# A change to a kernel

A Trainium2 kernel in raw Bass. Each change is traced through the code before it is run; then its result is given, and at the end why.

## The inputs

From the reference program:

~~~python
kernel_name = 'mk_recurrent_d2_jaxref_r4_4890a3'
~~~

The reference program's inputs, by name, type and shape:

~~~text
L0_attn_x: float32 [4, 1024, 512]
L0_attn_Wqkv: float32 [512, 1536]
L0_attn_bqkv: float32 [1536]
L0_attn_Wout: float32 [512, 512]
L0_attn_bout: float32 [512]
L0_attn_slopes: float32 [16]
L0_ffn_w_fc: float32 [2048, 512]
L0_ffn_w_proj: float32 [512, 2048]
L1_attn_wq: float32 [512, 512]
L1_attn_wk: float32 [512, 512]
L1_attn_wv: float32 [512, 512]
L1_attn_wo: float32 [512, 512]
L1_ffn_wq_gate: int32 [1408, 512]
L1_ffn_s_gate: float32 [1408]
L1_ffn_wq_up: int32 [1408, 512]
L1_ffn_s_up: float32 [1408]
L1_ffn_wq_down: int32 [512, 1408]
L1_ffn_s_down: float32 [512]
~~~

## The kernel

This version passes the check below. Parts that the changes do not touch are left out, as marked.

~~~python
import concourse.bass as bass
from concourse import mybir
from contextlib import ExitStack
F32 = mybir.dt.float32
F32R = mybir.dt.float32r
I32 = mybir.dt.int32
BF16 = mybir.dt.bfloat16
ALU = mybir.AluOpType
ACT = mybir.ActivationFunctionType
AX = mybir.AxisListType
P = 128
BATCH, SEQ, DIM, HEADS = 4, 1024, 512, 16
# ... lines 13 to 15 left out
CPB = SEQ // P
KD = DIM // P
HPG = P // HD
# ... lines 19 to 23 left out
def need(eng, sem, count):
    if isinstance(count, int) and count <= 0:
        return
    eng.wait_ge(sem, count)
def live(c, n):
    return not isinstance(c, int) or 0 <= c < n
def ticks(eng, first, loop_from, loop_to, last, tick):
    for t in range(first, loop_from):
# ... lines 32 to 46 left out
def two_pass(pe, out, a_hi, a_lo, w, ks, first, last):
    for k in ks:
        for n, a in enumerate((a_hi, a_lo)):
            mm = pe.matmul(out, a(k), w(k), start=(first and k == ks[0] and n == 0),
                           stop=(last and k == ks[-1] and n == 1))
    return mm
def cap(count, most):
    return min(count, most) if isinstance(count, int) else count
def layer0_attention(nc, x, Wqkv, bqkv, Wout, bout, slopes, s_out, w_fcT, w_projT, sums_out, stage, gamma_w):
# ... lines 56 to 59 left out
    with ExitStack() as ctx:
        sb = lambda name, shape, dt=F32: ctx.enter_context(nc.sbuf_tensor(f"l0_attn_{name}", shape, dt))
        sem = lambda name: ctx.enter_context(nc.semaphore(f"l0_attn_{name}"))
# ... lines 63 to 100 left out
        ps = lambda name, shape: ctx.enter_context(nc.psum_tensor(f"l0_attn_{name}", shape, F32))
# ... lines 102 to 134 left out
        def pieces_of(t, first, per_tick):
            return [n for n in range(per_tick * (t - first), per_tick * (t - first + 1)) if 0 <= n < 2 * PIECES]
# ... lines 137 to 245 left out
        def _(act):
# ... lines 247 to 253 left out
            def split(k):
                act.wait_ge(raw_in[k], 16)
                act.activation(wq_hi[:, k, :], raw_q[:, k, :], ACT.Copy).then_inc(w_hi_made, 1)
# ... lines 257 to 265 left out
            def tick(t, p):
                if t == -1:
                    split(0)
                    split(1)
                if t == 0:
                    split(2)
                    split(3)
# ... lines 273 to 307 left out
        def _(dve):
            def split(k):
                dve.wait_ge(w_hi_made, k + 1)
                dve.tensor_tensor(wq_lo[:, k, :], raw_q[:, k, :], fp32(wq_hi[:, k, :]), ALU.subtract).then_inc(w_lo_made, 1)
# ... lines 312 to 318 left out
            def tick(t, p):
                if isinstance(t, int) and t == -1:
                    split(0)
                    split(1)
                if isinstance(t, int) and t == 0:
                    split(2)
                    split(3)
                    dve.wait_ge(bias_in, 32)
                if isinstance(t, int) and t == 1:
# ... lines 328 to 331 left out
                if isinstance(t, int) and t == 0:
# ... lines 333 to 379 left out
                if live(c, CHUNKS):
                    need(dve, upd_done, c + 1)
                    kp = keep[:, bass.ds(c, 1)] if not isinstance(c, int) else keep[:, c:c + 1]
# ... lines 383 to 397 left out
        def _(pe):
            def turn(bank, src, done):
# ... lines 400 to 407 left out
            def tick(t, p):
                q = (p + 1) % 2
                if isinstance(t, int) and t == -1:
                    pe.wait_ge(made, 4)
                if isinstance(t, int) and t == 0:
                    pe.wait_ge(w_lo_made, KD)
                if isinstance(t, int) and t == 2:
# ... lines 415 to 421 left out
                if live(c, CHUNKS):
                    need(pe, masked_ready, HPG * (c - 1) + HPG)
                    need(pe, qkv_ready, 3 * c + 1)
                    turn(ps_qt, qkv[q][:, 0:DIM], qt_turned)
                    need(pe, qkv_ready, 3 * c + 2)
                    turn(ps_kt, qkv[q][:, DIM:2 * DIM], kt_turned)
# ... lines 428 to 431 left out
                if live(c, CHUNKS):
                    need(pe, s_ready, t - 2)
                    need(pe, xn_ready, c + 1)
                    turn(ps_x, xn[q], x_turned)
# ... lines 436 to 480 left out
def layer0_ffn(nc, x, s_in, stage, gamma_w, x1_out, xt_out, wqkvT, x_tiles, w_tile):
# ... lines 482 to 486 left out
    with ExitStack() as ctx:
        sb = lambda name, shape, dt=F32: ctx.enter_context(nc.sbuf_tensor(f"l0_ffn_{name}", shape, dt))
        sem = lambda name: ctx.enter_context(nc.semaphore(f"l0_ffn_{name}"))
# ... lines 490 to 502 left out
        small = lambda first, count: [w_tile[:, KD * FC + DIM * (first + i):KD * FC + DIM * (first + i + 1)].rearrange("p (k n) -> p k n", k=KD) for i in range(count)]
# ... lines 504 to 519 left out
        ps = lambda name, shape: ctx.enter_context(nc.psum_tensor(f"l0_ffn_{name}", shape, F32))
# ... lines 521 to 546 left out
        def _(sp):
# ... lines 548 to 556 left out
            def tick(t, p):
                if isinstance(t, int) and t == CHUNKS:
# ... lines 559 to 583 left out
        def _(pool):
# ... lines 585 to 597 left out
            def tick(t, p):
                if isinstance(t, int) and t == -1:
# ... lines 600 to 638 left out
        def _(act):
# ... lines 640 to 649 left out
            def tick(t, p):
# ... lines 651 to 663 left out
                for n in range(NF):
                    if live(t, CHUNKS):
# ... lines 666 to 670 left out
                        if isinstance(t, int) and t == 0 and n < 2:
# ... lines 672 to 682 left out
                if live(t, CHUNKS):
                    need(act, quant_h, G_N * t + G_SUM)
                    need(act, h_turned, NF * (t - 1))
                    if isinstance(t, int) and t == 0:
# ... lines 687 to 691 left out
                if isinstance(t, int) and t == CHUNKS + 1:
# ... lines 693 to 696 left out
        def _(dve):
# ... lines 698 to 704 left out
            def tick(t, p):
# ... lines 706 to 786 left out
                if isinstance(t, int) and t == CHUNKS + 1:
# ... lines 788 to 791 left out
        def _(pe):
            def turn(bank, src, done):
# ... lines 794 to 796 left out
            def tick(t, p):
                if isinstance(t, int) and t == -1:
                    pe.wait_ge(made, CONSTANTS)
                if isinstance(t, int) and t == 0:
                    pe.wait_ge(fc_expanded, KD)
                if isinstance(t, int) and t == 2:
                    pe.wait_ge(proj_expanded, KD)
                for n in range(NF):
# ... lines 805 to 811 left out
                    if live(c, CHUNKS):
                        need(pe, quant_h, G_N * c + G_CODES)
                        need(pe, ht_lo_ready, NF * c + n - 1)
                        turn(ps_turn[n % 2], hc[p][:, DIM * n:DIM * n + DIM], h_turned)
                c = t + 1
                if live(c, CHUNKS):
                    need(pe, ln_b, B_N * c + B_CODES)
                    need(pe, xt1_lo_ready, t - 3)
                    turn(ps_turn_x, codes[1 - p], c_turned)
# ... lines 821 to 829 left out
                if live(c, CHUNKS):
# ... lines 831 to 833 left out
                    turn(ps_turn_x, xn1[1 - p], f_turned)
            ticks(pe, *sched, tick)
def layer1_attention(nc, xt_in, wqkvT, rope_cos, rope_sin, yt_out, den_out, woT, gateT, upT, x_tiles, w_tile, wo_hi, wo_lo, stage):
    NT = BATCH * GROUPS
    G3 = 3 * P
    QB = SEQ // DIM
    STEPS = QB * CPB
    RING = 4
    XTS = 4
    PAIR = HPG // 2
    TURNS = CPB // 2
    SUMS = 2
    PER_SUM = CPB // SUMS
    ADDS = HPG // PAIR * (CPB - SUMS)
    R = HD // 2
    with ExitStack() as ctx:
        sb = lambda name, shape, dt=F32: ctx.enter_context(nc.sbuf_tensor(f"l1_attn_{name}", shape, dt))
        sem = lambda name: ctx.enter_context(nc.semaphore(f"l1_attn_{name}"))
        w_hi, w_lo = (w_tile[:, KD * 3 * DIM * i:KD * 3 * DIM * (i + 1)].rearrange("p (g k n) -> p k g n", k=KD, g=GROUPS) for i in range(2))
        cos_t, sin_t = sb("cos_t", [P, CPB, R]), sb("sin_t", [P, CPB, R])
        ident, ones = sb("ident", [P, P]), sb("ones", [P, HD])
        pick_max = sb("pick_max", [P, P], F32R)
        two = lambda name, shape, dt=F32: [sb(f"{name}{i}", shape, dt) for i in range(2)]
        minus_max = sb("minus_max", [P, CPB, P])
        xt = [x_tiles[:, i, :, :, :] for i in range(XTS)]
        x_tok = [sb(f"x_tok{i}", [P, 2, P]) for i in range(4)]
        swapped = sb("swapped", [P, 2 * HPG, R])
        qk_hi, qk_lo = ([w[:, :, :].rearrange("p (a c) n -> p a (c n)", a=2), sb(f"qk_{n}", [P, 2, SEQ], F32R)] for n, w in (("hi", wo_hi), ("lo", wo_lo)))
        ffn_raw = two("ffn_raw", [P, HID], I32)
        max_t = two("max_t", [P, DIM], F32R)
        v = two("v", [P, CPB, P])
        maxima = two("maxima", [P, CPB, HPG, 2])
        probs = [stage[:, HPG * DIM * i:HPG * DIM * (i + 1)].rearrange("p (h n) -> p h n", h=HPG) for i in range(RING)]
        summed = [[sb(f"summed{qb}_{i}", [P, HPG, DIM]) for i in range(SUMS)] for qb in range(QB)]
        y_sb, den_sb = two("y_sb", [P, DIM]), two("den_sb", [P, DIM])
        ps = lambda name, shape: ctx.enter_context(nc.psum_tensor(f"l1_attn_{name}", shape, F32))
        ps_sc = ps("ps_sc", [P, HPG, DIM])
        ps_max = ps("ps_max", [P, PAIR, DIM])
        ps_prep = ps("ps_prep", [P, 4, P])
        ps_y = ps("ps_y", [P, DIM])
        xt_ld = [sem(f"xt_ld{i}") for i in range(XTS)]
        y_den_stored = [sem(f"y_den_stored{i}") for i in range(QB)]
        proj_done, rope_step, proj_read = sem("proj_done"), sem("rope_step"), sem("proj_read")
        qk_turned, hi_ready, lo_ready = sem("qk_turned"), sem("hi_ready"), sem("lo_ready")
        max_done, max_read, max_ready = sem("max_done"), sem("max_read"), sem("max_ready")
        max_turned, max_t_ready = sem("max_turned"), sem("max_t_ready")
        score_done, exp_done, pv_done, added = sem("score_done"), sem("exp_done"), sem("pv_done"), sem("added")
        den_done, den_read, y_copied = sem("den_done"), sem("den_read"), sem("y_copied")
        later_in = sem("later_in")
        made, tabs_in, w_hi_made, others_made = sem("made"), sem("tabs_in"), sem("w_hi_made"), sem("others_made")
        CONSTANTS = 5 + HPG
        added_late, raw_ld, ffn_made, wo_hi_made = sem("added_late"), [sem(f"raw_ld{i}") for i in range(2)], sem("ffn_made"), sem("wo_hi_made")
        block = ctx.enter_context(nc.Block())
        def raw(g):
            tile = (summed[1][0], summed[1][1], summed[0][1])[g - 1]
            return tile[:, :, :].rearrange("p h n -> p (h n)")[:, 0:KD * G3].rearrange("p (k n) -> p k n", k=KD)
        EVENTS = {0: ("turn", 1, 3), 2: ("den", 2, 0), 4: ("turn", 0, 0), 6: ("max", 1, 0),
# ... lines 891 to 904 stand in the diff
                    return {"proj": (proj_read, CPB * m + i + 1), "turn": (lo_ready, TURNS * m + i + 1),
                            "max": (max_t_ready, QB * m + i + 1), "den": (den_read, QB * m + i + 1)}[kind]
        HALF = CPB // 2
        MAXIMA = ([(j, hp, 0) for j in range(HALF) for hp in range(PAIR)]
                  + [(j, hp, 0) for j in range(HALF, HALF + 2) for hp in range(PAIR)]
# ... lines 910 to 919 stand in the diff
            return (t - 2, 1, s) if s < CPB else (t - 1, 0, s - CPB)
        def quad_index(m, qb, kt):
            return STEPS * m + CPB * qb + kt
        def adds_with(m, qb, kt):
            r = max(kt % PER_SUM, 1)
            return ADDS * (QB * m + qb) + PAIR * ((PER_SUM - 1) * (kt // PER_SUM) + r)
        def shared(m):
            return isinstance(m, int) and m == NT - 1
        def shared_adds(qb, kt):
            return ADDS // PAIR * qb + (PER_SUM - 1) * (kt // PER_SUM) + max(kt % PER_SUM, 1)
        FFN_PIECES = 2 * KD + 2
        def ffn_matrix(n):
            return w_tile[:, HID * n:HID * (n + 1)] if n < 2 * KD else None
        def ffn_piece_at(t, s):
            if not isinstance(t, int) or t < NT:
                return None
            n = STEPS * (t - NT) + s - 12
            return n if 0 <= n < FFN_PIECES else None
        def parity(p, back):
            return (p + back) % 2
        def steps_of(t):
            return range(CPB if isinstance(t, int) and t == 1 else 0, STEPS)
        prep_banks = [ps_prep[:, :, :], ps_y[:, :].rearrange("p (a n) -> p a n", n=P), ps_sc[:, 3, :].rearrange("p (a n) -> p a n", n=P)]
        turn_bank = ps_sc[:, 2, :].rearrange("p (a n) -> p a n", n=P)
# ... lines 944 to 950 stand in the diff
            def load(m, c):
                if live(m, NT):
                    b = c % XTS
                    src = m % BATCH * CPB + c
                    need(sp, proj_done, CPB * m + c - XTS + 1)
                    sp.dma_start(fp32(xt[b][:, :, :, :]).rearrange("p h k n -> p (h k n)"),
                                 xt_in[src if isinstance(m, int) else sp.snap(src)]).then_inc(xt_ld[b], 16)
            def store(m, qb, ready, tile, out):
                if live(m, NT):
                    four = CPB // QB
                    at, grp = m % BATCH * CPB + qb * four, m // BATCH
                    if not isinstance(m, int):
                        at, grp = sp.snap(at), sp.snap(grp)
                    need(sp, ready, QB * m + qb + 1)
                    sp.dma_start(out[bass.ds(at, four), :, bass.ds(grp, 1), :].rearrange("c p a n -> p c (a n)"),
                                 tile[qb][:, :].rearrange("p (c n) -> p c n", n=P)).then_inc(y_den_stored[qb], 16)
            def prologue():
                w_in = wqkvT.rearrange("(k p) g n -> p k g n", p=P)
                for c in range(XTS, CPB):
                    load(0, c)
                for g in range(1, GROUPS):
                    sp.dma_start(raw(g), w_in[:, :, g, :]).then_inc(later_in, 16)
                    load(1, g - 1)
                load(1, 3)
            def load_raw(n):
                need(sp, ffn_made, n - 1)
                if n < 2 * KD:
                    source = (gateT, upT)[n // KD].rearrange("(k p) n -> p k n", p=P)[:, n % KD, :]
                    sp.dma_start(ffn_raw[n % 2][:, :], source).then_inc(raw_ld[n % 2], 16)
                else:
                    k = 2 * (n - 2 * KD)
                    sp.dma_start(ffn_raw[n % 2][:, 0:2 * DIM].bitcast(F32).rearrange("p (k n) -> p k n", k=2),
                                 woT.rearrange("(k p) n -> p k n", p=P)[:, k:k + 2, :]).then_inc(raw_ld[n % 2], 16)
            def load_ahead():
                need(sp, proj_done, CPB * NT)
                for c in range(CHUNKS // CPB):
                    sp.dma_start(fp32(x_tiles[:, c, :, :, :]).rearrange("p h k n -> p (h k n)"), xt_in[c]).then_inc(xt_ld[c], 16)
            def tick(t, p):
                late = isinstance(t, int) and t >= NT
                early = isinstance(t, int) and t == 1
                if not early:
                    load(t, 0)
# ... lines 993 to 1002 left out
                    load_raw(6)
                    load_raw(7)
                store(t - 2, 0, den_read, den_sb, den_out)
                if late and t == NT + 1:
                    load_raw(8)
                    load_raw(9)
                load(t, 4)
                load(t, 5)
                load(t, 6)
                store(t - 2, 1, y_copied, y_sb, yt_out)
                load(t, 7)
                store(t - 2, 1, den_read, den_sb, den_out)
                if late and t == NT:
                    for n in range(2, 6):
                        load_raw(n)
            prologue()
            ticks(sp, *sched, tick)
            for b in range(2):
                sp.wait_ge(y_den_stored[b], 32 * NT)
            for b in range(XTS):
                sp.wait_ge(xt_ld[b], 16 * (CPB // XTS) * NT)
        @block.scalar
        def _(act):
            def projected(m, c, b, bank):
                need(act, rope_step, 4 * (CPB * m + c) + 4)
                need(act, qk_turned, TURNS * m + c // 2 - 1)
                act.activation(x_tok[c % 4][:, :, :], bank[:, 0:2, :], ACT.Copy)
                need(act, pv_done, STEPS * (m - 2) + CPB + c + 1)
                act.activation(v[b][:, c, :], bank[:, 2, :], ACT.Copy).then_inc(proj_read, 1)
            def turned(m, i, b, bank):
                need(act, qk_turned, TURNS * m + i + 1)
                act.activation(qk_hi[b][:, :, 2 * P * i:2 * P * i + 2 * P], bank.rearrange("p (a c) n -> p a (c n)", a=2), ACT.Copy).then_inc(hi_ready, 1)
            def max_copied(m, i, bank):
                need(act, max_turned, QB * m + i + 1)
                act.activation(max_t[i][:, :], bank.rearrange("p a n -> p (a n)"), ACT.Copy).then_inc(max_t_ready, 1)
            def split(g):
                for k in (0, 2):
                    act.activation(w_hi[:, k:k + 2, g, :], raw(g)[:, k:k + 2, :], ACT.Copy).then_inc(w_hi_made, 1)
            def prologue():
                act.dma_start(cos_t[:, :, :], rope_cos.rearrange("(c p) f -> p c f", p=P)).then_inc(tabs_in, 16)
                act.dma_start(sin_t[:, :, :], rope_sin.rearrange("(c p) f -> p c f", p=P)).then_inc(tabs_in, 16)
                for i in range(TURNS - 1):
                    for c in ((0, 1, 2), (3, 4), (5, 6))[i]:
# ... lines 1046 to 1061 stand in the diff
                    m, qb, kt = quad(t, s)
                    if live(m, NT):
                        n = quad_index(m, qb, kt)
                        need(act, pv_done, n - RING + 1)
                        if not isinstance(m, int) or n >= RING:
                            if shared(m) and (qb or kt >= RING):
                                qb_was, kt_was = (CPB * qb + kt - RING) // CPB, (kt - RING) % CPB
                                need(act, added, ADDS * QB * m + shared_adds(qb_was, kt_was))
                                need(act, added_late, shared_adds(qb_was, kt_was))
                            elif qb == 0 and kt < RING:
                                need(act, added, adds_with(m - 1, 1, kt + RING))
                            else:
                                need(act, added, adds_with(m, (CPB * qb + kt - RING) // CPB, (kt - RING) % CPB))
                        for i in range(HPG // PAIR):
                            need(act, score_done, n + 1)
                            hs = slice(PAIR * i, PAIR * i + PAIR)
                            act.activation(probs[kt % RING][:, hs, :], ps_sc[:, hs, :], ACT.Exp, scale=ATT_SCALE).then_inc(exp_done, 1)
                    e = event(t, s)
                    if e:
                        kind, m, i = e
                        if kind == "proj":
                            projected(m, i, p, ps_prep[:, :, :])
                        elif kind == "turn":
                            turned(m, i, parity(p, EVENTS[s][1]), ps_prep[:, :, :])
                        elif kind == "max":
                            max_copied(m, i, ps_prep[:, :, :])
                        else:
                            need(act, den_done, QB * m + i + 1)
                            need(act, y_den_stored[i], 32 * m)
                            act.activation(den_sb[i][:, :], ps_prep[:, :, :].rearrange("p a n -> p (a n)"), ACT.Copy).then_inc(den_read, 1)
                    if kt_of(s) == 0:
                        m, qb = (t - 2, 0) if s == 0 else (t - 2, 1)
                        if live(m, NT):
                            need(act, pv_done, quad_index(m, qb, CPB - 1) + 1)
                            need(act, y_den_stored[qb], 32 * m)
                            act.activation(y_sb[qb][:, :], ps_y[:, :], ACT.Copy).then_inc(y_copied, 1)
            def kt_of(s):
                return s % CPB
            prologue()
            ticks(act, *sched, tick)
        @block.gpsimd
        def _(pool):
# ... lines 1104 to 1113 left out
                    pool.memset(fp32(pick_max[HD * h:HD * h + 1, :]), 1.0).then_inc(made, 1)
            def remainders():
                for g in range(1, GROUPS):
                    for k in (0, 2):
                        pool.wait_ge(w_hi_made, 2 * (g - 1) + k // 2 + 1)
                        pool.tensor_tensor(w_lo[:, k:k + 2, g, :], raw(g)[:, k:k + 2, :], fp32(w_hi[:, k:k + 2, g, :]), ALU.subtract).then_inc(others_made, 1)
                pool.wait_ge(others_made, 2 * (GROUPS - 1))
            def tick(t, p):
                for s in steps_of(t):
                    m, qb, kt = quad(t, s)
                    if live(m, NT) and kt % PER_SUM:
                        total = summed[qb][kt // PER_SUM]
                        n = quad_index(m, qb, kt)
                        for i in range(1 if shared(m) else HPG // PAIR):
                            hs = slice(PAIR * i, PAIR * i + PAIR)
                            need(pool, exp_done, 2 * n + i + 1)
                            if kt % PER_SUM > 1:
                                need(pool, added, ADDS * QB * m + shared_adds(qb, kt - 1) if shared(m) else adds_with(m, qb, kt - 1) - PAIR + i + 1)
                                old = total
                            else:
                                need(pool, den_done, QB * (m - 1) + qb + 1)
                                old = probs[(kt - 1) % RING]
                            pool.tensor_tensor(total[:, hs, :], old[:, hs, :], probs[kt % RING][:, hs, :], ALU.add).then_inc(added, 1)
            constants()
            remainders()
            ticks(pool, *sched, tick)
        @block.vector
        def _(dve):
            def rope(m, c, bank):
                n = CPB * m + c
                x = bank[:, 0:2, :].rearrange("p a (h d) -> p (a h) d", d=HD)
                tab = lambda t, lo, hi: t[:, c, lo:hi].rearrange("p (a f) -> p a f", a=1).to_broadcast([P, 2 * HPG, hi - lo])
                need(dve, proj_done, n + 1)
                dve.tensor_tensor(swapped[:, :, 0:R // 2], x[:, :, R // 2:R], tab(sin_t, 0, R // 2), ALU.mult).then_inc(rope_step, 1)
                dve.tensor_tensor(swapped[:, :, R // 2:R], x[:, :, 0:R // 2], tab(sin_t, R // 2, R), ALU.mult).then_inc(rope_step, 1)
                need(dve, rope_step, 4 * n + 2)
                dve.tensor_tensor(x[:, :, 0:R], x[:, :, 0:R], tab(cos_t, 0, R), ALU.mult).then_inc(rope_step, 1)
                need(dve, rope_step, 4 * n + 3)
                dve.tensor_tensor(x[:, :, 0:R], x[:, :, 0:R], swapped[:, :, :], ALU.add).then_inc(rope_step, 1)
            def low(m, b, i, bank):
                cols = slice(2 * P * i, 2 * P * i + 2 * P)
                need(dve, hi_ready, TURNS * m + i + 1)
# ... lines 1156 to 1166 stand in the diff
                    dve.tensor_reduce(minus_max[:, js, 0:P:HD], maxima[b][:, js, :, :], AX.X, ALU.max, negate=True).then_inc(max_ready, 1)
            def prologue():
                def maxima_of(first, end):
                    for i in range(first, end):
                        maximum(0, 0, i, early_pair(i))
                def early_rope(m, c):
                    need(dve, rope_step, 4 * (CPB * m + c))
                    rope(m, c, early_bank(m, c))
                dve.wait_ge(tabs_in, 32)
                early_rope(0, 0)
                early_rope(0, 1)
                early_rope(0, 2)
                low(0, 0, 0, turn_bank)
                early_rope(0, 3)
                early_rope(0, 4)
                low(0, 0, 1, turn_bank)
                early_rope(0, 5)
# ... lines 1184 to 1205 stand in the diff
                need(dve, exp_done, 2 * quad_index(m, qb, kt) + 2)
                if kt % PER_SUM > 1:
                    need(dve, added_late, shared_adds(qb, kt - 1))
                    old = total
                else:
                    need(dve, den_done, QB * (m - 1) + qb + 1)
                    old = probs[(kt - 1) % RING]
                dve.tensor_tensor(total[:, hs, :], old[:, hs, :], probs[kt % RING][:, hs, :], ALU.add).then_inc(added_late, 1)
            def ffn_piece(n):
                dve.wait_ge(raw_ld[n % 2], 16 * (n // 2 + 1))
                if n == 0:
                    dve.wait_ge(proj_done, CPB * NT)
                if n < 2 * KD:
                    dve.tensor_scalar(ffn_matrix(n), ffn_raw[n % 2][:, :], ZERO_POINT, None, ALU.subtract).then_inc(ffn_made, 1)
                else:
                    k, tile = 2 * (n - 2 * KD), ffn_raw[n % 2][:, 0:2 * DIM].bitcast(F32).rearrange("p (k n) -> p k n", k=2)
                    dve.wait_ge(score_done, quad_index(NT - 2, 1, CPB - 1) + 1)
                    dve.tensor_copy(wo_hi[:, k:k + 2, :], tile).then_inc(wo_hi_made, 1)
                    dve.wait_ge(wo_hi_made, k // 2 + 1)
                    dve.tensor_tensor(wo_lo[:, k:k + 2, :], tile, fp32(wo_hi[:, k:k + 2, :]), ALU.subtract).then_inc(ffn_made, 1)
            def tick(t, p):
                for s in steps_of(t):
                    todo = [(m, parity(p, back), i) for m, back, i in maxes(t, s)]
                    if todo:
                        maximum(*todo[0], ps_max[:, :, :])
# ... lines 1231 to 1241 stand in the diff
                            late_add(qb, kt)
                        n = ffn_piece_at(t, s)
                        if n is not None:
                            ffn_piece(n)
            prologue()
            ticks(dve, *sched, tick)
        @block.tensor
        def _(pe):
            head = lambda h: slice(HD * h, HD * h + HD)
            def scores(m, b, qb, kt, passes):
                n = quad_index(m, qb, kt)
                keys, queries = slice(P * kt, P * kt + P), slice(DIM * qb, DIM * qb + DIM)
                if passes[0] == 0:
                    if kt == 0:
                        need(pe, max_t_ready, QB * m + qb + 1)
                    need(pe, exp_done, 2 * n)
                for i in passes:
                    k, q = ((qk_hi, qk_hi), (qk_hi, qk_lo), (qk_lo, qk_hi), (None, None))[i]
                    for h in range(HPG):
                        r = head(h)
                        lhs, rhs = (k[b][r, 1, keys], q[b][r, 0, queries]) if k else (pick_max[r, :], max_t[qb][r, :])
                        mm = pe.matmul(ps_sc[:, h, :], lhs, rhs, start=(i == 0), stop=(i == 3), skip_group_check=True)
# ... lines 1264 to 1272 stand in the diff
                    mm = pe.matmul(pair[:, a, :], qk_hi[b][r, 0, P * j:P * j + P], qk_hi[b][r, 1, DIM * half:DIM * half + DIM],
                                   start=True, stop=True, skip_group_check=True)
                mm.then_inc(max_done, 1)
            def pv(m, b, qb, kt):
                n = quad_index(m, qb, kt)
                need(pe, exp_done, 2 * n + 2)
                if kt == 0:
                    need(pe, y_copied, QB * m + qb)
                for h in range(HPG):
                    mm = pe.matmul(ps_y[head(h), :], v[b][:, kt, head(h)], probs[kt % RING][:, h, :],
                                   start=(kt == 0), stop=(kt == CPB - 1), skip_group_check=True)
                mm.then_inc(pv_done, 1)
            def project(m, c, bank):
                b, g = c % XTS, m // BATCH
                need(pe, xt_ld[b], 16 * (CPB // XTS * m + c // XTS))
                cols = lambda w: (lambda k: w[:, k, bass.ds(g, 1), :].rearrange("p a n -> p (a n)"))
                three_pass(pe, bank[:, 0:3, :].rearrange("p a n -> p (a n)"), lambda k: xt[b][:, 0, k, :], lambda k: xt[b][:, 1, k, :],
                           cols(w_hi), cols(w_lo), KD, proj_done)
            def turn(m, i, bank):
                need(pe, proj_read, CPB * m + 2 * i + 2)
                for a in range(2):
                    for c in range(2):
                        mm = pe.transpose(bank[:, 2 * a + c, :], x_tok[(2 * i + c) % 4][:, a, :], ident[:, :])
                mm.then_inc(qk_turned, 1)
            def turn_max(m, i, bank):
                need(pe, max_ready, QB * m + i + 1)
                for j in range(HALF):
                    mm = pe.transpose(bank[:, j, :], minus_max[:, HALF * i + j, :], ident[:, :])
                mm.then_inc(max_turned, 1)
            def prepare(t, p, s):
                kind, m, i = event(t, s)
                need(pe, *released(t, s))
                if kind == "proj":
                    project(m, i, ps_prep[:, :, :])
                elif kind == "turn":
                    turn(m, i, ps_prep[:, :, :])
                elif kind == "max":
                    turn_max(m, i, ps_prep[:, :, :])
                else:
                    if shared(m):
                        need(pe, added, ADDS * QB * m + ADDS // PAIR * (i + 1))
                        need(pe, added_late, ADDS // PAIR * (i + 1))
                    else:
                        need(pe, added, ADDS * (QB * m + i + 1))
                    for k in range(SUMS):
                        for h in range(HPG):
                            mm = pe.matmul(ps_prep[head(h), :, :].rearrange("p a n -> p (a n)"), ones[:, :], summed[i][k][:, h, :],
                                           start=(k == 0), stop=(k == SUMS - 1), skip_group_check=True)
                    mm.then_inc(den_done, 1)
            def prologue():
                def early_project(m, c):
                    need(pe, proj_read, CPB * m + c - 2)
                    project(m, c, early_bank(m, c))
                def early_turn(m, i):
                    need(pe, lo_ready, TURNS * m + i)
# ... lines 1328 to 1334 stand in the diff
                early_project(0, 2)
                early_turn(0, 0)
                early_project(0, 3)
                early_project(0, 4)
                early_turn(0, 1)
                early_project(0, 5)
# ... lines 1341 to 1365 stand in the diff
                    m, qb, kt = quad(t, s)
                    mine = (m, parity(p, 0 if s < CPB else 1), qb, kt)
                    first, rest = ((0, 1), (2, 3)) if s % 2 else ((0,), (1, 2, 3))
                    if live(m, NT):
                        scores(*mine, first)
                    if todo:
                        u, b, i = todo[0]
                        maximum(u, b, i, ps_max, N_MAX * u + i)
                    if live(m, NT):
                        scores(*mine, rest)
# ... lines 1376 to 1385 stand in the diff
            ticks(pe, *sched, tick)
def layer1_ffn(nc, x1_in, xt_in, yt_in, den_in, downT, s_gate, s_up, s_down, out, x_tiles, w_tile, wo_hi, wo_lo, stage):
    x1_t = x1_in.rearrange("(c p) d -> c p d", p=P)
    out_t = out.rearrange("b (c p) d -> (b c) p d", p=P)
    KH = HID // P
    CB = 4
    BLOCKS = CHUNKS // CB
    Y_PIECES = GROUPS
    S_AFTER = {4: 0, 6: 1, 8: 2, 10: 3}
    with ExitStack() as ctx:
        sb = lambda name, shape, dt=F32: ctx.enter_context(nc.sbuf_tensor(f"l1_ffn_{name}", shape, dt))
        sem = lambda name: ctx.enter_context(nc.semaphore(f"l1_ffn_{name}"))
        two = lambda name, shape, dt=F32: [sb(f"{name}{i}", shape, dt) for i in range(2)]
        w_gate, w_up = (w_tile[:, KD * HID * i:KD * HID * (i + 1)].rearrange("p (k n) -> p k n", k=KD) for i in range(2))
        w_down = sb("w_down", [P, KH, DIM], F32R)
        sc_gate, sc_up, sc_down = sb("sc_gate", [P, KH]), sb("sc_up", [P, KH]), sb("sc_down", [P, DIM])
        yt, den = [stage[:, DIM * (14 + i):DIM * (15 + i)].rearrange("p (g n) -> p g n", g=GROUPS) for i in range(2)], two("den", [P, GROUPS, P])
        xt_ld = sem("xt_ld")
        yt_den_ld = [sem(f"yt_den_ld{i}") for i in range(2)]
        w_rows = lambda w: w.rearrange("(k p) n -> p k n", p=P)
        def load_xt(sp, t):
            for i in range(CB):
                src = CB * t + i
                sp.dma_start(fp32(x_tiles[:, i, :, :, :]).rearrange("p h k n -> p (h k n)"),
                             xt_in[src if isinstance(t, int) else sp.snap(src)]).then_inc(xt_ld, 16)
        PIECE = 3
        PIECE_AFTER = {6: 0, 8: 1, 9: 2, 10: 3}
        raw_down = two("raw_down", [P, PIECE, DIM], I32)
        raw_ld = [sem(f"raw_ld{i}") for i in range(2)]
        down_made, scales_in = sem("down_made"), sem("scales_in")
        def piece_of(n):
            return slice(PIECE * n, min(PIECE * n + PIECE, KH))
        ht_hi, ht_lo = (sb(f"ht_{n}", [P, KH, CB * P], F32R) for n in ("hi", "lo"))
        rows = lambda first, count: [stage[:, DIM * (first + i):DIM * (first + i + 1)] for i in range(count)]
        gate, mixed = rows(0, 2), rows(2, 2)
        yt_hi, yt_lo = two("yt_hi", [P, GROUPS, P], F32R), two("yt_lo", [P, GROUPS, P], F32R)
        s_sb, x1, g_sb, res = rows(4, CB), rows(8, 2), rows(10, 2), rows(12, 2)
        ps = lambda name: [ctx.enter_context(nc.psum_tensor(f"l1_ffn_{name}{i}", [P, DIM], F32)) for i in range(2)]
        ps_gate, ps_up, ps_s, ps_down = ps("ps_gate"), ps("ps_up"), ps("ps_s"), ps("ps_down")
        x1_ld, stored = ([sem(f"{n}{i}") for i in range(2)] for n in ("x1_ld", "stored"))
        inverted, y_scaled, yt_hi_ready, yt_lo_ready = sem("inverted"), sem("y_scaled"), sem("yt_hi_ready"), sem("yt_lo_ready")
        gate_done, up_done, silu_done, mixed_ready = sem("gate_done"), sem("up_done"), sem("silu_done"), sem("mixed_ready")
# ... lines 1428 to 1433 left out
        def _(sp):
            def load_y(t, i):
                if live(t, BLOCKS):
                    b, c = i % 2, CB * t + i
                    src = c if isinstance(t, int) else sp.snap(c)
# ... lines 1439 to 1442 left out
            def load_x1(t, i):
                b, c = i % 2, CB * t + i
                need(sp, added, c - 1)
                sp.dma_start(x1[b][:, :], x1_t[c if isinstance(t, int) else sp.snap(c)]).then_inc(x1_ld[b], 16)
            def store(t, i):
                b, c = i % 2, CB * t + i
                need(sp, added, c + 1)
                sp.dma_start(out_t[c if isinstance(t, int) else sp.snap(c)], res[b][:, :]).then_inc(stored[b], 16)
# ... lines 1451 to 1460 left out
            def tick(t, p):
                load_y(t, 2)
                load_y(t, 3)
                if isinstance(t, int) and t == 0:
# ... lines 1465 to 1468 left out
                if isinstance(t, int) and t == 0:
# ... lines 1470 to 1533 left out
        def _(dve):
            def tick(t, p):
                for j in range(KH):
# ... lines 1537 to 1547 left out
                    if isinstance(t, int) and t == 0 and j in PIECE_AFTER:
# ... lines 1549 to 1576 left out
        def _(pe):
            def product(out_bank, w, j):
                for k in range(KD):
                    for half in range(2):
                        mm = pe.matmul(out_bank[:, :].rearrange("p (c n) -> p c n", n=P), w[:, k, P * j:P * j + P], x_tiles[:, :, half, k, :], start=(k == half == 0), stop=(k == KD - 1 and half == 1))
                return mm
            def tick(t, p):
# ... lines 1584 to 1599 left out
                for i in range(CB):
                    c, cols = CB * t + i, slice(P * i, P * i + P)
                    if isinstance(t, int) and t == i == 0:
# ... lines 1603 to 1657 left out
~~~

## The check

Each version is built for the chip and then run in the instruction-level simulator with its race detector on. The run must end, and the outputs must be finite and agree with the reference within bounds. A version can fail by a data race, a semaphore race, a deadlock, NaN or inf, wrong values, a read of memory that it has not written, or a refusal by the build. The simulator fills memory that was never written with NaN and refuses most reads of bytes that still belong to an earlier tile.

## Change 1, to the kernel above

~~~diff
--- before.py
+++ after.py
@@ -891,14 +891,17 @@
                   8: ("turn", 0, 1), 10: ("den", 2, 1), 12: ("turn", 0, 2), 14: ("max", 1, 1)}
         for c in range(CPB):
             EVENTS[2 * c + 1] = ("proj", 0, c)
+        FIRST_EVENTS = {8: ("proj", 1, 3), 10: ("turn", 1, 1)}
         def event(t, s):
+            if isinstance(t, int) and t == 1 and s in FIRST_EVENTS:
+                return FIRST_EVENTS[s]
             kind, back, i = EVENTS[s]
             return (kind, t - back, i) if live(t - back, NT) else None
         def released(t, s):
             while True:
                 t, s = (t, s - 1) if s else (t - 1, STEPS - 1)
-                if isinstance(t, int) and t < 0:
-                    return None
+                if isinstance(t, int) and (t < 1 or t == 1 and s < CPB):
+                    return proj_read, CPB + 3
                 e = event(t, s)
                 if e:
                     kind, m, i = e
@@ -910,10 +913,18 @@
                   + [(j, hp, 1) for j in range(HALF) for hp in range(PAIR)]
                   + [(j, hp, 0) for j in range(HALF + 2, CPB) for hp in range(PAIR)]
                   + [(j, hp, 1) for j in range(HALF, CPB) for hp in range(PAIR)])
+        FIRST_MAXIMA = [(j, hp, half) for qb in range(QB) for half in range(QB) for j in range(HALF * qb, HALF * qb + HALF) for hp in range(PAIR)]
         N_MAX = len(MAXIMA)
-        FIRST_LATE, LAST_QB0 = 10, 19
-        TURNS_FOR = {0: 2, 8: 3, 12: 4}
+        FIRST_LATE, LAST_QB0, EARLY_MAXIMA = 10, 19, 18
+        TURNS_FOR, FIRST_TURNS_FOR = {0: 2, 8: 3, 12: 4}, {0: 2, 8: 4}
+        def maximum_of(m, i):
+            return (FIRST_MAXIMA if isinstance(m, int) and m == 0 else MAXIMA)[i]
+        def last_of_qb0(m):
+            return N_MAX // QB - 1 if isinstance(m, int) and m == 0 else LAST_QB0
         def maxes(t, s):
+            if isinstance(t, int) and t == 1:
+                first = EARLY_MAXIMA + 3 * (s - CPB)
+                return [(i // N_MAX, 1 - i // N_MAX, i % N_MAX) for i in range(first, first + 3)]
             first = 2 * s + FIRST_LATE
             return [(t - 1 + i // N_MAX, 1 - i // N_MAX, i % N_MAX) for i in (first, first + 1) if live(t - 1 + i // N_MAX, NT)]
         def quad(t, s):
@@ -944,7 +955,7 @@
         def early_bank(m, c):
             return prep_banks[(CPB * m + c + 1) % 3]
         def early_pair(i):
-            return ps_sc[:, 0:PAIR, :] if i <= LAST_QB0 and i % 2 == 0 else ps_max[:, :, :]
+            return ps_sc[:, 0:PAIR, :] if i % 2 == 0 else ps_max[:, :, :]
         sched = (1, 2, NT, NT + 1)
         @block.sync
         def _(sp):
@@ -1046,16 +1057,15 @@
                         projected(0, c, 0, early_bank(0, c))
                     turned(0, i, 0, turn_bank)
                 projected(0, 7, 0, early_bank(0, 7))
+                projected(1, 0, 1, early_bank(1, 0))
                 turned(0, 3, 0, turn_bank)
-                projected(1, 0, 1, early_bank(1, 0))
                 act.wait_ge(later_in, 16 * (GROUPS - 1))
                 split(1)
                 projected(1, 1, 1, early_bank(1, 1))
+                split(2)
                 turned(1, 0, 1, turn_bank)
-                split(2)
                 projected(1, 2, 1, early_bank(1, 2))
                 split(3)
-                projected(1, 3, 1, early_bank(1, 3))
                 max_copied(0, 0, turn_bank)
             def tick(t, p):
                 for s in steps_of(t):
@@ -1156,11 +1166,11 @@
                 dve.tensor_tensor(qk_lo[b][:, :, cols], bank.rearrange("p (a c) n -> p a (c n)", a=2),
                                   fp32(qk_hi[b][:, :, cols]), ALU.subtract).then_inc(lo_ready, 1)
             def maximum(m, b, i, pair):
-                j, hp, half = MAXIMA[i]
+                j, hp, half = maximum_of(m, i)
                 need(dve, max_done, N_MAX * m + i + 1)
                 dve.tensor_reduce(maxima[b][:, j, PAIR * hp:PAIR * hp + PAIR, half:half + 1], pair, AX.X, ALU.max).then_inc(max_read, 1)
-                if i in (LAST_QB0, N_MAX - 1):
-                    qb = int(i != LAST_QB0)
+                if i in (last_of_qb0(m), N_MAX - 1):
+                    qb = int(i == N_MAX - 1)
                     js = slice(HALF * qb, HALF * (qb + 1))
                     need(dve, max_turned, QB * (m - 1) + qb + 1)
                     need(dve, max_read, N_MAX * m + i + 1)
@@ -1184,22 +1194,18 @@
                 maxima_of(0, 2)
                 early_rope(0, 6)
                 maxima_of(2, 4)
+                early_rope(0, 7)
                 low(0, 0, 2, turn_bank)
-                early_rope(0, 7)
-                maxima_of(4, 7)
+                maxima_of(4, 6)
+                early_rope(1, 0)
+                maxima_of(6, 8)
                 low(0, 0, 3, turn_bank)
-                maxima_of(7, 8)
-                early_rope(1, 0)
-                maxima_of(8, 11)
                 early_rope(1, 1)
-                maxima_of(11, 14)
+                maxima_of(8, 12)
                 low(1, 1, 0, turn_bank)
-                maxima_of(14, 15)
                 early_rope(1, 2)
-                maxima_of(15, 18)
-                early_rope(1, 3)
                 dve.wait_ge(made, CONSTANTS)
-                maxima_of(18, 26)
+                maxima_of(12, EARLY_MAXIMA)
             def late_add(qb, kt):
                 m, hs = NT - 1, slice(PAIR, HPG)
                 total = summed[qb][kt // PER_SUM]
@@ -1231,11 +1237,13 @@
                     e = event(t, s - 1) if s else None
                     if e and e[0] == "turn":
                         low(e[1], parity(p, EVENTS[s - 1][1]), e[2], ps_prep[:, :, :])
-                    for a in todo[1:]:
+                    for a in todo[1:2]:
                         maximum(*a, ps_max[:, :, :])
                     e = event(t, s)
                     if e and e[0] == "proj":
                         rope(e[1], e[2], ps_prep[:, :, :])
+                    for a in todo[2:]:
+                        maximum(*a, ps_max[:, :, :])
                     if isinstance(t, int) and t >= NT:
                         m, qb, kt = quad(t, s - 1) if s else quad(t - 1, STEPS - 1)
                         if m == NT - 1 and kt % PER_SUM:
@@ -1264,9 +1272,10 @@
                 if passes[-1] == 3:
                     mm.then_inc(score_done, 1)
             def maximum(m, b, i, pair, read):
-                j, hp, half = MAXIMA[i]
-                if i in TURNS_FOR:
-                    need(pe, hi_ready, TURNS * m + TURNS_FOR[i])
+                j, hp, half = maximum_of(m, i)
+                turns = FIRST_TURNS_FOR if isinstance(m, int) and m == 0 else TURNS_FOR
+                if i in turns:
+                    need(pe, hi_ready, TURNS * m + turns[i])
                 need(pe, max_read, read)
                 for a in range(PAIR):
                     r = head(PAIR * hp + a)
@@ -1328,7 +1337,7 @@
                     turn(m, i, turn_bank)
                 def maxima_of(first, end):
                     for i in range(first, end):
-                        maximum(0, 0, i, early_pair(i), i if i > LAST_QB0 else i - 1)
+                        maximum(0, 0, i, early_pair(i), i - 1)
                 pe.wait_ge(made, CONSTANTS)
                 early_project(0, 0)
                 early_project(0, 1)
@@ -1341,25 +1350,21 @@
                 maxima_of(0, 2)
                 early_project(0, 6)
                 maxima_of(2, 4)
+                early_project(0, 7)
                 early_turn(0, 2)
-                early_project(0, 7)
-                maxima_of(4, 7)
+                maxima_of(4, 6)
+                early_project(1, 0)
+                maxima_of(6, 8)
                 early_turn(0, 3)
-                maxima_of(7, 8)
-                early_project(1, 0)
-                maxima_of(8, 11)
                 early_project(1, 1)
-                maxima_of(11, 14)
+                maxima_of(8, 12)
                 early_turn(1, 0)
-                maxima_of(14, 15)
                 early_project(1, 2)
-                maxima_of(15, 18)
-                early_project(1, 3)
-                maxima_of(18, 21)
+                maxima_of(12, EARLY_MAXIMA)
                 need(pe, lo_ready, TURNS + 1)
                 turn_max(0, 0, turn_bank)
-                maxima_of(21, 26)
-                need(pe, proj_read, CPB + 4)
+                need(pe, proj_read, CPB + 3)
+                need(pe, max_read, EARLY_MAXIMA - 1)
             def tick(t, p):
                 for s in steps_of(t):
                     todo = [(u, parity(p, back), i) for u, back, i in maxes(t, s)]
@@ -1376,10 +1381,12 @@
                     m, qb, kt = quad(t, s - 1) if s else quad(t - 1, STEPS - 1)
                     if live(m, NT):
                         pv(m, parity(p, 0 if s <= CPB else 1), qb, kt)
-                    for u, b, i in todo[1:]:
+                    for u, b, i in todo[1:2]:
                         maximum(u, b, i, ps_max, N_MAX * u + i)
                     if event(t, s):
                         prepare(t, p, s)
+                    for u, b, i in todo[2:]:
+                        maximum(u, b, i, ps_max, N_MAX * u + i)
                 if isinstance(t, int) and t == 1:
                     pe.wait_ge(others_made, 2 * (GROUPS - 1))
             prologue()
~~~

### Trace

1. Hunks in order.
- Events: `FIRST_EVENTS` puts ("proj",1,3) at t=1,s=8 and ("turn",1,1) at s=10. `released` now ends in `proj_read, CPB + 3`.
- Tables: `FIRST_MAXIMA`, `EARLY_MAXIMA = 18`, `FIRST_TURNS_FOR`, and `maxes` with three maxima per step at t=1.
- `early_pair` alternates ps_sc banks 0-1 and ps_max for every early maximum.
- ACT prologue: `projected(1,0)` goes before `turned(0,3)`, `split(2)` before `turned(1,0)`, and `projected(1,3)` is dropped.
- DVE `maximum`: new end-of-qb0 index. DVE prologue reordered. Tick splits `todo` into [1:2] and [2:].
- PE `maximum`, prologue order and final waits; PE tick gets the same split.

2. Constants. HD=32 gives HPG=4, PAIR=2, CPB=8, STEPS=16, QB=2. MAXIMA has 8+4+8+4+8=32 entries, so N_MAX=32 and LAST_QB0=19 ends 8+4+8. FIRST_MAXIMA has 2·2·4·2=32. Its entries 0-15 cover j 0-3 with both halves, so `N_MAX // QB - 1` = 15 completes qb0, and 31 completes j 4-7. The reduce at i=15 reads `maxima[b][:, js]` with js 0-3, all written, behind `need(dve, max_read, 16)`.

3. Does `maxes` skip or repeat? At t=1, s=8 gives 18,19,20; s=11 gives 27-29; s=12 gives 30, 31 and (1,0); s=15 gives (1,7),(1,8),(1,9). At t=2, s=0, first=10 gives m=1, i=10. There is no gap. Parity at p=1: back 1 gives buffer 0 for m=0, and back 0 gives buffer 1 for m=1. Symbolic m takes MAXIMA and 19, right for every m above 0.

4. Are keys turned before each maximum? A turn covers 256 columns. Entries 0-7 use half 0 and queries j 0-3, hence turns 0,1: `{0: 2}`. Entry 8 starts half 1: `8: 4` waits for all four. For m=1, i=0 falls at s=12 and needs hi_ready 6, which `turned(1,1)` at s=10 supplies. i=8 at s=15 needs 7, from turn 2 at s=12. All hold.

5. Parity of the moved turn: ACT uses `parity(p, EVENTS[s][1])` and EVENTS[10][1] is 2, a den entry. Does that pick the wrong qk buffer? (p+2)%2 = p, the same as back 0. DVE's `low` at s=11 uses EVENTS[10][1] likewise. At s=9 the previous event is a proj, so no `low` runs. The replaced den event was m=-1, not live; the replaced turn (1,1) reappears at s=10.

6. Prologue banks. early_bank index is (n+1)%3: c=7 takes bank 2 (ps_sc[3]), (1,0) bank 0 (ps_prep), (1,1) bank 1 (ps_y), (1,2) bank 2. Each `early_project` waits proj_read n-2: n=8 waits 6, so c=5, the earlier user of bank 0, has been read; n=10 waits 8, c=7. Turn bank ps_sc[2]: each early turn waits lo_ready for the previous one, and `turn_max` waits lo_ready 5.

7. Early maxima: maximum i waits `max_read` ≥ i-1, so i-2, on the same banks, was read. i=0..17 alternate. Scores at s=8 write ps_sc banks 0-3. Banks 0-1 were last read by i=16, closed by `need(pe, max_read, EARLY_MAXIMA - 1)` = 17; bank 2 by max_t_ready 1; bank 3 by proj_read 11. Maximum 18 on ps_max waits max_read 18, after i=17.

8. Deadlock in the prologue? Orders run side by side (P project, T turn, M maxima, r rope):
PE: …P5, M0-1, P6, M2-3, P7, T2, M4-5, P8, M6-7, T3, P9, M8-11, T(1,0), P10, M12-17, turn_max.
DVE: …r5, M0-1, r6, M2-3, r7, low2, M4-5, r8, M6-7, low3, r9, M8-11, low(1,0), r10, M12-17.
ACT: …c5, c6, turned2, c7, c8, turned3, split1, c9, split2, turned(1,0), c10, split3, max_copied.
low2 needs hi_ready 3 from turned2, needing T2; T2 needs proj_read 6 and lo_ready 2, both earlier. c8 needs rope_step 36 (r8) and qk_turned 3 (T2). T3 needs proj_read 8, from c7, ahead of c8. low3 needs turned3, which follows c8; r8 precedes low3. T(1,0) needs proj_read 10 from c9; r9 precedes. turn_max needs max_ready 1, after M15. Every wait points earlier.

9. x_tok ring of four. (1,0) overwrites slot 0, holding c=4, after qk_turned 3. (1,2) and (1,3) wait 4+1-1=4, turn 3 of m=0. (1,4), now before turn(1,1), writes slot 0 of (1,0) with wait 5, turn(1,0). (1,5) writes slot 1, same turn. (1,6) writes slot 2, wait 6, turn(1,1) at s=10, ahead of s=13. So delaying the turn past proj 4 destroys nothing.

10. ps_prep in t=1. s=8 project waits proj_read 11. s=9: `released` finds proj (1,3), proj_read 12. s=10 turn waits 13, and itself needs 12. s=11 project waits lo_ready 6, which DVE's `low` supplies between todo[0] and todo[1]. PE issues M27, M28 before that project; M28 needs read 28 from M27. DVE's order M27, low, M28, rope, M29 matches PE's M27, M28, project, M29, so no cycle. s=12 turn waits proj_read 14, equal to its own need. s=13 waits lo_ready 7; s=14 turn_max(0,1) needs max_ready 2, produced with M31 at s=12.

11. `swapped`: the tick's `rope` lacks the explicit `rope_step 4n` wait used by `early_rope`. The Trainium skill says the VectorE pipeline drain does not make a same-engine read-after-write safe; does rope(1,3) overwrite `swapped` while rope(1,2) reads it? The chain orders both.

12. Loads: `load(1,3)` in the SP prologue covers project (1,3) wherever it sits; `load(1,7)` needs proj_done 12, met at s=8 and used at s=15. v[1] for (1,3) is fresh. `split` order changes only w_hi for g ≥ 1; raw tiles still end at w_hi_made waits in Pool. `minus_max` is written at i=15 after DVE's `made` wait, since M12 follows it. Loop t=2,s=0: `released` looks at (t-1,15), proj 7, unaffected by FIRST_EVENTS.

13. Weighing: the riskiest new access is the first scores matmul into ps_sc after sixteen-plus alternating early maxima, closed by max_read 17, proj_read 11 and max_t_ready 1. Next is turn(1,1) after proj (1,4), closed by the qk_turned 5 wait. No fault was met; the forecast is that the run ends with correct outputs.

Verdict before the run: it passes the check (chance of passing: 91 in 100).

### Result

The version passed the check.

## Why change 1 passed

A near version deadlocked:

~~~text
DeadlockException: Deadlock detected!
simulate(): machine quiescent with 19 timeline(s) still parked — deadlock:
  core 0 I-5984: parked on SemWait { wait: SyncWait { sync_type: semaphore, id: 198, ant_name: Some("l1_attn_proj_done"), wait_mode: sem_ge_imm, wait_value: Some(12), wait_reg: None }, receive_overhead_ns: 0 }
  core 0 I-6349: parked on SemWait { wait: SyncWait { sync_type: semaphore, id: 199, ant_name: Some("l1_attn_rope_step"), wait_mode: sem_ge_imm, wait_value: Some(48), wait_reg: None }, receive_overhead_ns: 4 }
[cut]
~~~

From that version to this one:

~~~diff
--- before.py
+++ after.py
@@ -901,6 +901,6 @@
             while True:
                 t, s = (t, s - 1) if s else (t - 1, STEPS - 1)
-                if isinstance(t, int) and t < 0:
-                    return None
+                if isinstance(t, int) and (t < 1 or t == 1 and s < CPB):
+                    return proj_read, CPB + 3
                 e = event(t, s)
                 if e:
~~~

The easiest place to break is the first event of t=1. `FIRST_EVENTS` makes s=8 the projection `("proj", 1, 3)`, and the last projection in PE's prologue is now (1,2). `prepare` first executes `need(pe, *released(t, s))`, which asks for the release of the previous event.

With the near version's `t < 0` test, the walk back from s=8 reaches t=1, s=7. `EVENTS[7]` is `("proj", 0, 3)`, live as m=1, so `released` returns `proj_read` with 8·1+3+1 = 12. That step never runs: at t=1 `steps_of` starts at CPB. ACT raises the twelfth `proj_read` only after handling projection (1,3), so PE waits for the result of the matmuls it has yet to issue.

The message fits. `proj_done` 12 is the count that both SP's `load(1, 7)` and DVE's `rope` for n=11 wait for, and `rope_step` 48 = 4·11+4 is ACT's `projected` wait. PE's own wait is likely among the cut lines.

The line `t == 1 and s < CPB` stops the walk at the unexecuted steps and gives `return proj_read, CPB + 3`. That is 11, already supplied by prologue projection (1,2). The rule comes from the code: a wait must not ask for a count that its own instruction must first enable. Before the change, 12 was safe, because the prologue itself projected (1,3).

The trace in hindsight. The forecast was right. Step 10 decided it: "s=8 project waits proj_read 11", then 12 at s=9 and 13 at s=10, all of which recount correctly. It did not say that the old walk would have returned 12 at s=8, the cycle the near version met.

Step 13 is false in one place: turn(1,1) "closed by the qk_turned 5 wait". That wait guards slot 0, read by turn(1,0). Turn (1,1) reads slots 2 and 3; projection (1,6), the first to overwrite one of them, waits for 6, as step 9 had it. The pass settles, in the simulator, the doubts about prologue order, the ps_sc banks and `swapped`; a run on a chip is not run.

To carry over. When work moves from a prologue into the first loop trip, walk any helper that derives a wait from the previous event back over the steps that this trip skips, and check that the returned count is already supplied.
